# A change to a kernel

A Trainium2 kernel in raw Bass. Each change is traced through the code before it is run; then its result is given, and at the end why.

## The inputs

From the reference program:

~~~python
kernel_name = 'mk_flamingo_gated_d2_seqx_r8_a7bb2d'
~~~

The reference program's inputs, by name, type and shape:

~~~text
x: float32 [64, 64, 256]
ctx_2048: float32 [64, 64, 256]
g_xattn: float32 [2]
g_ffn: float32 [2]
L0_xattn_q_w: float32 [256, 2048]
L0_xattn_q_b: float32 [2048]
L0_xattn_k_w: float32 [256, 2048]
L0_xattn_k_b: float32 [2048]
L0_xattn_v_w: float32 [256, 2048]
L0_xattn_v_b: float32 [2048]
L0_xattn_ki_w: float32 [256, 2048]
L0_xattn_ki_b: float32 [2048]
L0_xattn_vi_w: float32 [256, 2048]
L0_xattn_vi_b: float32 [2048]
L0_xattn_o_w: float32 [2048, 256]
L0_xattn_o_b: float32 [256]
L0_xattn_nq_s: float32 [2048]
L0_xattn_nkt_s: float32 [2048]
L0_xattn_nki_s: float32 [2048]
L0_ffn_W: float32 [256, 256]
L0_ffn_b: float32 [256]
L0_ffn_lora_A: float32 [8, 16, 256]
L0_ffn_lora_B: float32 [8, 256, 16]
L0_ffn_gate_w: float32 [8, 256]
L0_ffn_gate_b: float32 [8]
L1_ffn_A: float32 [8, 64, 256]
L1_ffn_Bw: float32 [8, 256, 64]
L1_ffn_Wg: float32 [8, 256]
~~~

## The kernel

This version passes the check below. Parts that the changes do not touch are left out, as marked.

~~~python
from contextlib import ExitStack
from types import SimpleNamespace
import concourse.bass as bass
from concourse import mybir
F32 = mybir.dt.float32
F32R = mybir.dt.float32r
I32 = mybir.dt.int32
ALU = mybir.AluOpType
ACT = mybir.ActivationFunctionType
AXX = mybir.AxisListType.X
P = 128
BATCH, SEQ, D = 64, 64, 256
H, HD = 16, 128
INNER = H * HD
DC = D // P
NT = 4
GT = NT * P
NG = BATCH * SEQ // GT
# ... lines 19 to 25 left out
class Signal:
    def __init__(self, sem, per):
        self.sem, self.per = sem, per
    def wait(self, eng, g, i):
        value = g * self.per + (i + 1)
        if isinstance(g, int) and value <= 0:
            return
        eng.wait_ge(self.sem, value)
class Chain:
    def __init__(self, eng, sem):
        self.eng, self.sem, self.base, self.n = eng, sem, 0, 0
# ... lines 37 to 41 left out
    def wait(self):
        self.eng.wait_ge(self.sem, self.base + self.n)
# ... lines 44 to 57 left out
def moments(dve, chain, mean, var_eps, t, stats):
    chain.mark(dve.tensor_tensor(mean, stats[:, :, 1], stats[:, :, 4], ALU.add))
    chain.mark(dve.tensor_tensor(t, stats[:, :, 1], stats[:, :, 4], ALU.subtract))
# ... lines 61 to 72 left out
def shared_state(nc, stack):
    def sb(name, shape):
        return stack.enter_context(nc.sbuf_tensor(name, shape, F32))
    def sem(name):
        return stack.enter_context(nc.semaphore(name))
    return SimpleNamespace(
# ... lines 79 to 96 left out
        cin_in=Signal(sem("cin_in_rest"), 16))
# ... lines 98 to 106 left out
def first_attention(nc, shared, late, x, ctx, g_xattn, g_ffn, b0, gate_b, q_w, q_b, ki_w, ki_b, vi_w, vi_b, o_w, o_b, nq_s, nki_s, x1_dram):
# ... lines 108 to 116 left out
    with ExitStack() as stack:
        def sb(name, shape, dt=F32):
            return stack.enter_context(nc.sbuf_tensor(name, shape, dt))
        def sem(name):
            return stack.enter_context(nc.semaphore(name))
        def signal(name, per):
            return Signal(sem(name), per)
# ... lines 124 to 130 left out
        ident, xin, cin, xs, cs, xres, tg = (shared.ident, shared.tokens, shared.context, shared.xs, shared.cs,
# ... lines 132 to 162 left out
        logit = sb("logit", [P, NT, SEQ])
        expo = sb("expo", [P, NT, SEQ])
        prob = sb("prob", [P, NT, SEQ])
        rr = sb("rr", [P, NT, SEQ])
# ... lines 167 to 170 left out
        banks = [stack.enter_context(nc.psum_tensor(f"bank{i}", [P, 512], F32)) for i in range(8)]
# ... lines 172 to 187 left out
        cin_in = signal("cin_in", 16)
# ... lines 189 to 220 left out
        def weight_parts(i):
            n, c = NAMES[i]
            if n == "o":
                half = slice(c * H // 2, (c + 1) * H // 2)
# ... lines 225 to 227 left out
        def low_part(eng, i):
            hi, lo = weight_parts(i)
            eng.wait_ge(s_whi, i + 1)
            eng.tensor_tensor(lo, raw[i % RAW_SLOTS][:, :], hi.bitcast(F32), ALU.subtract).then_inc(s_wlo[i % 2], 1)
# ... lines 232 to 235 left out
        def _(sp):
            src = {"q": q_w, "k": ki_w, "v": vi_w}
            def view(t, g):
                return t[g] if isinstance(g, int) else t[bass.ds(g, 1)].rearrange("g p t d -> p (g t) d")
            def load_inputs(g):
                gr_read.wait(sp, g, -1)
                sp.dma_start(xin[:, :, :], view(x_t, g)).then_inc(xin_in.sem, 16)
                sp.dma_start(cin[:, :, :], view(c_t, g)).then_inc(cin_in.sem, 16)
            def store(g):
                x1_ready.wait(sp, g, 1)
                sp.dma_start(view(x1_dram, g), xres[:, :, :]).then_inc(x1_out.sem, 16)
            def load_rest():
                w0, a0, b0, a1, b1, gates = raw_weights(shared)
                lora_w, lora_a, lora_b, gate_w, exp_a, exp_b, wg1 = late
                gr_read.wait(sp, NG - 1, NT - 1)
                sp.dma_start(xin[:, :, :], view(x1_dram, 0)).then_inc(shared.x1_in.sem, 16)
                sp.dma_start(cin[:, :, :], view(c_t, 0)).then_inc(shared.cin_in.sem, 16)
                for n, v in enumerate((gate_w, wg1)):
                    sp.dma_start(gates[:, n, :], v).then_inc(shared.s_raw, 16)
                for o in range(2):
                    sp.dma_start(b1[:, o, :, :],
                                 exp_b[:, o * P:(o + 1) * P, :].rearrange("e p r -> p e r")).then_inc(shared.s_raw, 16)
                split_lo.wait(sp, NG - 1, 1)
                sp.dma_start(w0, lora_w.rearrange("(c p) d -> p c d", p=P)).then_inc(shared.s_raw, 16)
                sp.dma_start(a0, lora_a.rearrange("e r d -> (e r) d")).then_inc(shared.s_raw, 16)
                for o in range(2):
                    sp.dma_start(b0[:, o, :, :],
                                 lora_b[:, o * P:(o + 1) * P, :].rearrange("e p r -> p e r")).then_inc(shared.s_raw, 16)
                sp.dma_start(a1, exp_a.rearrange("e r d -> (e r) d").rearrange("(c p) d -> p c d", p=P)).then_inc(
                    shared.s_raw, 16)
            for j, v in enumerate((q_b, nq_s, nki_s, ki_b, vi_b)):
                sp.dma_start(vrow[j * H:(j + 1) * H, :], v.rearrange("(h d) -> h d", h=H)).then_inc(s_vec, 16)
            for i, (n, c) in enumerate(NAMES):
                slot = i % RAW_SLOTS
                if i >= RAW_SLOTS:
                    before = i - RAW_SLOTS
                    sp.wait_ge(s_wlo[before % 2], before // 2 + 1)
                    if before < 4:
                        sp.wait_ge(s_prep, 1 + tr_use(before // 2, before % 2, 3))
                if n == "o":
                    half = o_w.rearrange("(h p) d -> p h d", h=H)[:, c * H // 2:(c + 1) * H // 2, :]
                    sp.dma_start(raw[slot][:, :].rearrange("p (h d) -> p h d", d=D), half).then_inc(s_raw[slot], 16)
                else:
                    sp.dma_start(raw[slot][:, :], src[n][c * P:(c + 1) * P, :]).then_inc(s_raw[slot], 16)
                if i == 1:
                    load_inputs(0)
            def group(g, last):
                if not last:
                    load_inputs(g + 1)
                if not (isinstance(g, int) and g == 0):
                    store(g - 1)
                    x1_out.wait(sp, g - 1, 15)
                sp.dma_start(xres[:, :, :], view(x_t, g)).then_inc(xres_in.sem, 16)
            group(0, False)
            with sp.Fori(1, NG - 1) as g:
# ... lines 291 to 321 left out
        def _(act):
            act.wait_ge(s_gate, 32)
            act.activation(tg[:, :], tg[:, :], ACT.Tanh).then_inc(s_tanh, 1)
            def high_part(i):
                raw_in(act, i)
                act.activation(weight_parts(i)[0], raw[i % RAW_SLOTS][:, :], ACT.Copy).then_inc(s_whi, 1)
# ... lines 328 to 333 left out
            def transposed(g, t):
                tr_full.wait(act, g, t)
                act.activation(xs[:, :, t * P:(t + 1) * P],
                               tr_ps[:, 0:D].rearrange("p (c n) -> p c n", c=DC), ACT.Copy)
                act.activation(cs[:, :, t * P:(t + 1) * P],
                               tr_ps[:, D:2 * D].rearrange("p (c n) -> p c n", c=DC), ACT.Copy).then_inc(tr_read.sem, 1)
            def split(g):
                tr_read.wait(act, g, NT - 1)
                if isinstance(g, int) and g == 0:
# ... lines 343 to 346 left out
                act.activation(ct_hi[:, :, :], cs[:, :, :], ACT.Copy).then_inc(split_hi.sem, 1)
                act.activation(xt_hi[:, :, :], xs[:, :, :], ACT.Copy).then_inc(split_hi.sem, 1)
# ... lines 349 to 355 left out
            def project(g, h, j):
                pj_full.wait(act, g, 3 * h + j)
                bank = pj_ps[(3 * h + j) % 2]
                if j == 0:
                    act.activation(k_sb[:, h % 2, :], bank[:, :], ACT.Identity,
                                   bias=vecs[:, 3 * H + h:3 * H + h + 1]).then_inc(pj_read.sem, 1)
                elif j == 1:
                    t = 2 * (h % 2)
                    act.activation(v_sb[:, (h // 2) % 2, t:t + 2, :],
                                   bank[:, :].rearrange("p (t n) -> p t n", t=2), ACT.Copy).then_inc(pj_read.sem, 1)
                else:
                    act.activation(q_sb[:, :], bank[:, :], ACT.Identity, scale=qscale[:, h:h + 1],
# ... lines 368 to 405 left out
        def _(pe):
# ... lines 407 to 412 left out
            def bank():
                if use[0] >= PREP_BANKS:
                    pe.wait_ge(s_prepev, use[0] - PREP_BANKS + 1)
                use[0] += 1
                return banks[(use[0] - 1) % PREP_BANKS]
            def turn_weight(n):
                for c in range(DC):
                    i = 2 * n + c
                    raw_in(pe, i)
                    for f in range(4):
                        assert use[0] == tr_use(n, c, f)
                        b = bank()
# ... lines 425 to 429 left out
            def gram_matrix(n):
                pe.wait_ge(s_prepev, tr_use(n, DC - 1, 3) + 1)
                for c in range(DC):
                    b = bank()
# ... lines 434 to 437 left out
            def transposes(g, t):
                tr_read.wait(pe, g, t - 1)
                if t > 0 and not (isinstance(g, int) and g == 0):
                    gr_read.wait(pe, g, t - 1)
                if t == 0:
                    xn_ready.wait(pe, g, 0)
                    cin_in.wait(pe, g, 15)
                    rr_ready.wait(pe, g, -1)
                for s, src in enumerate((xin, cin)):
# ... lines 447 to 478 left out
            def scores(g, h):
                pj_read.wait(pe, g, 3 * h + 2)
                pt_ready.wait(pe, g, h + 1 - ATT_LAG)
                for t in range(NT):
                    for b in range(2):
                        s = slice(t * P + b * SEQ, t * P + (b + 1) * SEQ)
                        last = pe.matmul(at_ps[b * SEQ:(b + 1) * SEQ, t * SEQ:(t + 1) * SEQ],
                                         q_sb[:, s], k_sb[:, h % 2, s], start=True, stop=True)
                last.then_inc(qk_full.sem, 1)
            def output(g, h):
                ao_ready.wait(pe, g, h)
                for t in range(NT):
                    if h % H == 0 and t % 2 == 0:
                        x1_ready.wait(pe, g + h // H - 1, t // 2)
                    s = slice(t * P, (t + 1) * P)
# ... lines 494 to 500 left out
            def values(g, h):
                b = bank_for(g, 3 * h + 1)
                pair = slice((h - h % 2) * HD, (h - h % 2 + 2) * HD)
                for i in range(2):
                    t = 2 * (h % 2) + i
                    s = slice(t * P, (t + 1) * P)
# ... lines 507 to 510 left out
            def project(g, h, j):
# ... lines 512 to 515 left out
                cols = slice(h * HD, (h + 1) * HD)
                for c in range(DC):
                    last = three(b[:, :], (w_hi[n][:, c, cols], w_lo[n][:, c, cols]), (hi[:, c, :], lo[:, c, :]),
# ... lines 519 to 551 left out
            pe.transpose(bank()[:, 0:5 * H], vrow[:, :], ident[0:5 * H, 0:5 * H]).then_inc(s_prep, 1)
            pe.wait_ge(s_ones, 1)
            pe.wait_ge(s_chain, BSQ_READY)
            pe.matmul(bank()[:, 0:2 * H], ones[:, :], bsq[:, :, :].rearrange("p n h -> p (n h)"),
# ... lines 556 to 577 left out
        def _(dve):
# ... lines 579 to 614 left out
            def gram_sums(g, t):
                gr_full.wait(dve, g, t)
                for n, (b, src) in enumerate(((gr_ps, xin), (tr_ps, cin))):
# ... lines 618 to 620 left out
            def square_norms(g):
                gr_read.wait(dve, g, NT - 1)
                for n in range(2):
                    half = slice(n * NT, (n + 1) * NT)
# ... lines 625 to 635 left out
            def score_factors(g):
                rk_full.wait(dve, g, 0)
                for t in range(NT):
                    for b in range(2):
                        rows = slice(b * SEQ, (b + 1) * SEQ)
                        last = dve.tensor_scalar(rr[rows, t, :], tr_ps[rows, t * P + b * SEQ:t * P + (b + 1) * SEQ],
                                                 rqk[rows, t:t + 1], float(HD) ** -0.5, ALU.mult, ALU.mult)
                last.then_inc(rr_ready.sem, 1)
            def split(g):
                for n, (lo, hi, src) in enumerate(((ct_lo, ct_hi, cs), (xt_lo, xt_hi, xs))):
                    split_hi.wait(dve, g, n)
                    dve.tensor_tensor(lo[:, :, :], src[:, :, :], hi[:, :, :].bitcast(F32),
                                      ALU.subtract).then_inc(split_lo.sem, 1)
            def prob_copy(g, h):
                pt_full.wait(dve, g, h)
                for q in range(2):
                    for b in range(2):
                        src = at_ps[q * SEQ:(q + 1) * SEQ, 0:2 * P].rearrange("p (t s) -> p t s", t=2)
                        last = dve.tensor_copy(pt[b * SEQ:(b + 1) * SEQ, q::2, b * SEQ:(b + 1) * SEQ],
                                               src[:, :, b * SEQ:(b + 1) * SEQ])
                last.then_inc(pt_ready.sem, 1)
            def attn_lo(g, h):
                v = 4 * H + h % H
                ao_hi_ready.wait(dve, g, h)
                dve.scalar_tensor_tensor(out=ao_lo[:, :], in0=pv_ps[:, :], scalar=vecs[:, v:v + 1],
                                         in1=ao_hi[:, :].bitcast(F32), op0=ALU.add,
                                         op1=ALU.subtract).then_inc(ao_ready.sem, 1)
            def logits(g, h):
# ... lines 664 to 666 left out
                chain.link(dve.tensor_tensor(logit[:, :, :], at_ps[:, 0:NT * SEQ].rearrange("p (t l) -> p t l", t=NT),
                                             rr[:, :, :], ALU.mult))
                chain.link(dve.tensor_reduce(rmax[:, :], logit[:, :, :], AXX, ALU.max))
                dve.tensor_tensor(logit[:, :, :], logit[:, :, :],
                                  rmax[:, :].unsqueeze(2).to_broadcast([P, NT, SEQ]),
                                  ALU.subtract).then_inc(l_ready.sem, 1)
            def probabilities(g, h):
# ... lines 674 to 676 left out
                dve.tensor_tensor(prob[:, :, :], expo[:, :, :], rinv[:, :].unsqueeze(2).to_broadcast([P, NT, SEQ]),
                                  ALU.mult).then_inc(p_ready.sem, 1)
            def residual(g, i):
# ... lines 680 to 682 left out
                rows = xres[:, 2 * i:2 * i + 2, :].rearrange("p t d -> p (t d)")
                dve.scalar_tensor_tensor(out=rows, in0=o_ps[i][:, :], scalar=tg[:, 0:1], in1=rows,
# ... lines 685 to 734 left out
            weight_copies(1)
            low_part(dve, 2)
            low_part(dve, 4)
            gram_copies(1)
            dve.wait_ge(s_prepev, PREP_USES)
            dve.wait_ge(s_tanh, 1)
            dve.wait_ge(s_bias, 48)
            dve.tensor_scalar(obias[:, :], obias[:, :], tg[:, 0:1], None, ALU.mult).then_inc(s_obias, 1)
            dve.tensor_scalar(shared.bias0[:, :], shared.bias0[:, :], tg[:, 2:3], None, ALU.mult)
            low_part(dve, 6)
            gram_sums(0, 0)
            gram_sums(0, 1)
            split(0)
            gram_sums(0, 2)
            gram_sums(0, 3)
            square_norms(0)
            norm_factors(0)
            for h in range(H):
                if h == ATT_LAG:
                    dve.wait_ge(s_ptzero, 1)
                step(0, h, True, False)
            done = chain.n
            with dve.Fori(1, NG - 1) as g:
                chain.start(done + (g - 1) * CHAIN_PER)
                for h in range(H):
                    step(g, h, False, False)
                assert chain.n == CHAIN_PER, chain.n
            chain.start(done + (NG - 2) * CHAIN_PER)
            for h in range(H + ATT_LAG):
                step(NG - 1, h, False, True)
            for i in range(2):
                residual(NG - 1, i)
def remaining_layers(nc, shared, x1_dram, ctx, out):
    CHAIN_PER = 92
    LAG = {"A": 0, "B": 1, "C": 2}
    c_t = ctx.rearrange("b s d -> (b s) d").rearrange("(g t p) d -> g p t d", g=NG, p=P)
    out_t = out.rearrange("b s d -> (b s) d").rearrange("(g t p) d -> g p t d", g=NG, p=P)
    C0, C1 = E0 * R0, E1 * R1
    CT1 = C1 // P
    B_NT = 2 * NT
    with ExitStack() as stack:
        def sb(name, shape, dt=F32):
            return stack.enter_context(nc.sbuf_tensor(name, shape, dt))
        def sem(name):
            return stack.enter_context(nc.semaphore(name))
        def signal(name, per):
            return Signal(sem(name), per)
        def both(name, shape):
            return sb(name + "_hi", shape, F32R), sb(name + "_lo", shape, F32R)
        w0t = both("w0t", [P, DC, D])
        a0t = both("a0t", [P, DC, C0 + E0])
        b0t = both("b0t", [P, D])
        a1t = both("a1t", [P, DC, C1])
        g1t = both("g1t", [P, DC, E1])
        b1t = both("b1t", [P, CT1, D])
        raw_w0, raw_a0, raw_b0, raw_a1, raw_b1, raw_g = raw_weights(shared)
        ident, tg, bias0, gbias, prefer = shared.ident, shared.tg, shared.bias0, shared.gbias, shared.prefer
        tgh = sb("tgh", [P, 1])
        stats = sb("stats2", [P, NT, 6])
        mean = sb("mean2", [P, NT])
        var_eps = sb("var_eps2", [P, NT])
        ntmp = sb("ntmp2", [P, NT])
        rstd = [shared.rstd] + [sb(f"rstd{n}", [P, NT]) for n in (1, 2)]
        shift = [shared.shift] + [sb(f"shift{n}", [P, NT]) for n in (1, 2)]
        x1 = shared.tokens
        x1b = sb("x1b", [P, NT, D])
        xn1 = sb("xn1", [P, NT, D])
        xt1_f = sb("xt1_f", [P, DC, GT])
        xt1 = both("xt1", [P, DC, GT])
        xa = sb("xa", [P, NT, C0])
        lg0 = sb("lg0", [P, NT, E0])
        work = sb("work", [P, NT, E0])
        pick = [sb(f"pick{i}", [P, NT, E0]) for i in range(2)]
        top = sb("top", [P, 2, NT])
        best = sb("best", [P, NT])
        gexp = sb("gexp", [P, NT])
        gw = sb("gw", [P, 2, NT])
        gates = sb("gates", [P, NT, E0])
        xg = sb("xg", [P, NT, C0])
        xgt = both("xgt", [P, GT])
# ... lines 815 to 820 stand in the diff
        th = sb("th", [P, B_NT, DC, D])
        x3 = sb("x3", [P, NT, D])
        xn3 = sb("xn3", [P, NT, D])
        xt3_f = sb("xt3_f", [P, DC, GT])
        xt3 = both("xt3", [P, DC, GT])
        lg1 = sb("lg1", [P, NT, E1])
        ex1 = sb("ex1", [P, NT, E1])
        coef = sb("coef", [P, NT, E1])
        hm = sb("hm", [P, NT, C1])
        hmt_f = sb("hmt_f", [P, NT, CT1, P])
        hmt = both("hmt", [P, NT, CT1, P])
        result = sb("result", [P, NT, D])
        banks = [stack.enter_context(nc.psum_tensor(f"ban2k{i}", [P, 512], F32)) for i in range(8)]
        s_prep = sem("s_prep2")
        s_prep_hi = sem("s_prep_hi")
        s_prep_lo = sem("s_prep_lo")
        s_chain = sem("s_chain2")
        x1_in, cin_in = shared.x1_in, shared.cin_in
        out_sent = signal("out_sent", 16)
        x1b_ready = signal("x1b_ready", 1)
        scales = [shared.scales] + [signal(f"scales{n}", 1) for n in (1, 2)]
# ... lines 842 to 847 stand in the diff
        lg0_ready = signal("lg0_ready", 2)
        gap_ready = signal("gap_ready", 1)
        gexp_ready = signal("gexp_ready", 1)
        xg_ready = signal("xg_ready", 1)
        xgt_hi_ready = signal("xgt_hi_ready", 1)
        xgt_ready = signal("xgt_ready", 1)
        x2_ready = signal("x2_ready", 2)
        ct_ready = signal("ct_ready", 2)
        csum_ready = signal("csum_ready", 1)
        x2c_ready = signal("x2c_ready", 1)
        th_ready = signal("th_ready", B_NT)
        x3_ready = signal("x3_ready", 2)
        x3_copied = signal("x3_copied", 1)
        xt3_hi_ready = signal("xt3_hi_ready", 2)
        xt3_ready = signal("xt3_ready", 2)
        lg1_ready = signal("lg1_ready", 1)
        lg1_read = signal("lg1_read", 1)
        ex1_ready = signal("ex1_ready", 1)
        hm_ready = signal("hm_ready", NT)
        hmt_hi_ready = signal("hmt_hi_ready", NT)
        hmt_ready = signal("hmt_ready", NT)
        y_ready = signal("y_ready", 2)
        RING = [("xt1", range(2), "A", xt1_hi_ready), ("ct", range(2), "B", ct_ready),
                ("aff", range(B_NT // 2), "B", th_ready), ("xa", range(2), "A", lg0_ready),
                ("aff", range(B_NT // 2, B_NT - 3), "B", th_ready), ("xt3", range(2), "C", xt3_hi_ready),
                ("aff", range(B_NT - 3, B_NT), "B", th_ready), ("h", range(1), "C", hm_ready),
                ("lg", range(1), "C", lg1_read), ("h", range(1, 3), "C", hm_ready), ("xg", range(1), "A", xgt_ready),
                ("h", range(3, NT), "C", hm_ready), ("lora", range(2), "A", x2_ready),
                ("hm", range(NT), "C", hmt_hi_ready), ("att", range(2), "B", x3_ready),
                ("y", range(2), "C", y_ready)]
        full = {name: signal(f"{name}_full", js.stop) for name, js in {name: js for name, js, _, _ in RING}.items()}
        USES = [(name, i, part, read) for name, js, part, read in RING for i in js]
        PLACE = {(name, i): u for u, (name, i, _, _) in enumerate(USES)}
        assert len(USES) % len(banks) == 0
        def bank_of(name, i):
            return banks[PLACE[name, i] % len(banks)]
        def token_major(bank):
            return bank[:, :].rearrange("p (t c n) -> p t c n", t=2, c=DC)
        def feature_major(buf, i):
            return buf[:, :, 2 * i * P:2 * (i + 1) * P].rearrange("p c (t n) -> p t c n", t=2)
        block = stack.enter_context(nc.Block())
        @block.sync
        def _(sp):
            def at(t, g):
                return t[g] if isinstance(g, int) else t[bass.ds(g, 1)].rearrange("g p t d -> p (g t) d")
            def load_x1(g):
                xn1_ready.wait(sp, g - 1, 0)
# ... lines 895 to 901 stand in the diff
                y_ready.wait(sp, g, 1)
                sp.dma_start(at(out_t, g), result[:, :, :]).then_inc(out_sent.sem, 16)
            shared.x1_out.wait(sp, NG - 1, 15)
            load_x1(1)
            load_x1(2)
            load_ctx(1)
            load_x1(3)
            load_ctx(2)
            with sp.Fori(3, NG - 1) as i:
                load_x1(i + 1)
                store(i - 3)
                load_ctx(i)
            store(NG - 4)
            load_ctx(NG - 1)
            for g in range(NG - 3, NG):
                store(g)
            out_sent.wait(sp, NG - 1, 15)
        @block.gpsimd
        def _(pool):
            def biased(g):
                x1_in.wait(pool, g, 15)
                x2_ready.wait(pool, g - 1, 1)
                pool.tensor_tensor(x1b[:, :, :], x1[:, :, :], bias0[:, :].unsqueeze(1).to_broadcast([P, NT, D]),
                                   ALU.add).then_inc(x1b_ready.sem, 1)
            def low_parts(g, whole, parts, hi_ready, ready):
                for j in range(2):
# ... lines 928 to 933 stand in the diff
                if "B" in parts:
                    csum_ready.wait(pool, i - 1, 0)
                    x2_ready.wait(pool, i - 1, 1)
                    x3_ready.wait(pool, i - 2, 1)
                    pool.tensor_tensor(x2c[:, :, :], x2[:, :, :], csum[:, :].unsqueeze(2).to_broadcast([P, NT, D]),
# ... lines 939 to 944 stand in the diff
                        pool.tensor_tensor(lo, whole, hi.bitcast(F32), ALU.subtract).then_inc(hmt_ready.sem, 1)
# ... lines 946 to 957 stand in the diff
            return [
                ([(raw_w0[:, o, c * P:(c + 1) * P], P, c * D + o * P) for c in range(DC) for o in range(2)],
                 [(0, DC * D, [t[:, :, :].rearrange("p c d -> p (c d)") for t in w0t])]),
                ([(raw_a0[:, c * P:(c + 1) * P], P, c * C0) for c in range(DC)]
                 + [(raw_g[:, w, c * P:(c + 1) * P], E0, DC * C0 + (w * DC + c) * E0) for w in range(2) for c in range(DC)],
                 [(c * C0, C0, [t[:, c, 0:C0] for t in a0t]) for c in range(DC)]
                 + [(DC * C0 + c * E0, E0, [t[:, c, C0:C0 + E0] for t in a0t]) for c in range(DC)]
                 + [(DC * C0 + DC * E0, DC * E1, [t[:, :, :].rearrange("p c e -> p (c e)") for t in g1t])]),
                ([(raw_b0[:, o, :, :].rearrange("p e r -> p (e r)"), P, o * P) for o in range(2)],
                 [(0, D, [t[:, :] for t in b0t])]),
                *[([(raw_a1[:, r, c * P:(c + 1) * P], P, r * P) for r in range(CT1)],
                   [(0, C1, [t[:, c, :] for t in a1t])]) for c in range(DC)],
                *[([(raw_b1[:, o, 2 * k:2 * k + 2, :].rearrange("p e r -> p (e r)"), P, (k - k0) * D + o * P)
                    for k in (k0, k0 + 1) for o in range(2)],
                   [(0, 2 * D, [t[:, k0:k0 + 2, :].rearrange("p k d -> p (k d)") for t in b1t])])
                  for k0 in range(0, CT1, 2)],
            ]
        @block.scalar
        def _(act):
            def normalise(g, n, src, dst, ready):
                scales[n].wait(act, g, 0)
                for t in range(NT):
                    last = act.activation(dst[:, t, :], src[:, t, :], ACT.Identity, scale=rstd[n][:, t:t + 1],
                                          bias=shift[n][:, t:t + 1])
                last.then_inc(ready.sem, 1)
            def turned(g, name, whole, hi, ready):
                for i in range(2):
                    full[name].wait(act, g, i)
                    for dst in (whole, hi):
                        if dst is not None:
                            last = act.activation(feature_major(dst, i), token_major(bank_of(name, i)), ACT.Copy)
                    last.then_inc(ready.sem, 1)
            def sigmoids(g, js, live):
                for j in js if live else ():
                    full["aff"].wait(act, g, j)
                    act.activation(th[:, j, :, :].rearrange("p c d -> p (c d)"), bank_of("aff", j)[:, :], ACT.Tanh,
                                   scale=0.5 * float(SEQ) ** -0.5).then_inc(th_ready.sem, 1)
            def iteration(i, parts, last=False):
                a, b, c = i, i - 1, i - 2
                if "A" in parts:
                    turned(a, "xt1", xt1_f, xt1[0], xt1_hi_ready)
                if "B" in parts:
                    turned(b, "ct", ct, None, ct_ready)
                sigmoids(b, range(B_NT // 2), "B" in parts)
                if "C" in parts:
                    normalise(c, 2, x3, xn3, xn3_ready)
                if "A" in parts:
                    for k in range(2):
                        full["xa"].wait(act, a, k)
                        act.activation(xa[:, 2 * k:2 * k + 2, :],
                                       bank_of("xa", k)[:, 0:2 * (C0 + E0)].rearrange("p (t n) -> p t n", t=2)[:, :, 0:C0],
                                       ACT.Copy).then_inc(xa_ready.sem, 1)
                sigmoids(b, range(B_NT // 2, B_NT - 3), "B" in parts)
                if "C" in parts:
                    turned(c, "xt3", xt3_f, xt3[0], xt3_hi_ready)
                sigmoids(b, range(B_NT - 3, B_NT), "B" in parts)
                if "A" in parts and not last:
                    normalise(a + 1, 0, x1, xn1, xn1_ready)
                if "C" in parts:
                    out_sent.wait(act, c - 1, 15)
                    act.activation(result[:, :, :], x3[:, :, :], ACT.Copy).then_inc(x3_copied.sem, 1)
# ... lines 1019 to 1024 stand in the diff
                if "C" in parts:
                    lg1_ready.wait(act, c, 0)
                    act.activation(ex1[:, :, :], lg1[:, :, :], ACT.Exp).then_inc(ex1_ready.sem, 1)
                if "C" in parts:
                    for t in range(NT):
                        full["hm"].wait(act, c, t)
                        for dst in (hmt_f, hmt[0]):
                            end = act.activation(dst[:, t, :, :].rearrange("p k n -> p (k n)"), bank_of("hm", t)[:, :],
                                                 ACT.Copy)
# ... lines 1034 to 1039 stand in the diff
                for at, n, dst in parts:
                    end = act.activation(dst[0], banks[u][:, at:at + n], ACT.Copy)
                end.then_inc(s_prep_hi, 1)
            iteration(0, "A")
            iteration(1, "AB")
            with act.Fori(2, NG - 1) as i:
                iteration(i, "ABC")
            iteration(NG - 1, "ABC", last=True)
            iteration(NG, "BC")
            iteration(NG + 1, "C")
        @block.tensor
        def _(pe):
            def three(out, lhs, rhs, start, stop, **kw):
                pairs = [(0, 0), (0, 1), (1, 0)]
                for n, (a, b) in enumerate(pairs):
                    last = pe.matmul(out, lhs[a], rhs[b], start=start and n == 0, stop=stop and n == 2, **kw)
                return last
            pe.wait_ge(shared.s_raw, 9 * 16)
            for u, (blocks, _) in enumerate(prep_uses()):
                for src, rows, at in blocks:
                    last = pe.transpose(banks[u][:, at:at + rows], src, ident[0:rows, 0:rows])
                last.then_inc(s_prep, 1)
            pe.wait_ge(s_prep_lo, 2)
            AWAKE = {(0, "xg"): 14, (1, "aff"): 16, (1, "xg"): 10, (2, "aff"): 4, (NG + 1, "h"): 6}
            def take(i, parts, before, name, j):
                u = PLACE[name, j]
                for back in range(len(banks), 2 * len(USES), len(banks)):
                    v, it = (u - back) % len(USES), i - (0 if back <= u else (back - u - 1) // len(USES) + 1)
                    prev, k, part, read = USES[v]
                    if part in (parts if back <= u else before):
                        read.wait(pe, it - LAG[part], k)
                        break
                return banks[u % len(banks)]
            def stay_awake(i, name, bank):
                for _ in range(AWAKE.get((i, name), 0) if isinstance(i, int) else 0):
                    pe.matmul(bank[:, :], w0t[0][:, 0, 0:P], w0t[0][:, :, :].rearrange("p c d -> p (c d)"),
                              start=True, stop=True)
            def gate_logits(g, tiles):
                for t in tiles:
                    xt3_ready.wait(pe, g, t // 2)
                    s = slice(t * P, (t + 1) * P)
                    for c in range(DC):
                        last = three(bank_of("lg", 0)[:, t * E1:(t + 1) * E1], [h[:, c, s] for h in xt3],
                                     [h[:, c, :] for h in g1t], start=c == 0, stop=c == DC - 1)
                if t == NT - 1:
                    last.then_inc(full["lg"].sem, 1)
            def stage(name, js, g, i, parts, before):
                def bank(j):
                    return take(i, parts, before, name, j)
                def turned(j, src):
                    b = bank(j)
                    for t in range(2):
                        for c in range(DC):
                            last = pe.transpose(b[:, (t * DC + c) * P:(t * DC + c + 1) * P],
                                                src[:, 2 * j + t, c * P:(c + 1) * P], ident[:, :])
                    last.then_inc(full[name].sem, 1)
                if name == "xt1":
                    xn1_ready.wait(pe, g, 0)
                    for j in range(2):
                        turned(j, xn1)
                elif name == "ct":
                    cin_in.wait(pe, g, 15)
                    for j in range(2):
                        turned(j, cin)
                elif name == "xt3":
                    xn3_ready.wait(pe, g, 0)
                    for j in range(2):
                        turned(j, xn3)
# ... lines 1108 to 1119 stand in the diff
                        b = bank(j)
                        if j == 0:
                            stay_awake(i, name, b)
                        xt1_ready.wait(pe, g, j)
                        for t in range(2):
                            s = slice((2 * j + t) * P, (2 * j + t + 1) * P)
                            for c in range(DC):
                                last = three(b[:, t * (C0 + E0):(t + 1) * (C0 + E0)], [h[:, c, s] for h in xt1],
                                             [h[:, c, :] for h in a0t], start=c == 0, stop=c == DC - 1)
                        last.then_inc(full[name].sem, 1)
                elif name == "att":
                    for j in range(2):
                        ct_ready.wait(pe, g, j)
                        th_ready.wait(pe, g, 4 * j + 3)
                        b = bank(j)
                        for t in range(2):
                            for c in range(DC):
                                for h in range(2):
                                    tok = (2 * j + t) * P + h * SEQ
                                    last = pe.matmul(b[h * SEQ:(h + 1) * SEQ, t * D:(t + 1) * D],
                                                     ct[:, c, tok:tok + SEQ], th[:, 4 * j + 2 * t + h, c, :],
                                                     start=c == 0, stop=c == DC - 1)
                        last.then_inc(full[name].sem, 1)
                elif name == "xg":
                    b = bank(0)
                    stay_awake(i, name, b)
                    xg_ready.wait(pe, g, 0)
                    for t in range(NT):
                        last = pe.transpose(b[:, t * P:(t + 1) * P], xg[:, t, :], ident[:, :])
                    last.then_inc(full[name].sem, 1)
                elif name == "lora":
                    xgt_ready.wait(pe, g, 0)
                    for j in range(2):
                        b = bank(j)
                        for t in range(2):
                            s = slice((2 * j + t) * P, (2 * j + t + 1) * P)
                            dst = b[:, t * D:(t + 1) * D]
                            for c in range(DC):
                                three(dst, [h[:, c, s] for h in xt1], [h[:, c, :] for h in w0t],
                                      start=c == 0, stop=False)
                            last = three(dst, [h[:, s] for h in xgt], [h[:, :] for h in b0t], start=False, stop=True)
                        last.then_inc(full[name].sem, 1)
                elif name == "lg":
                    bank(0)
                    gate_logits(g, (0, 1))
                elif name == "h":
                    for t in js:
                        b = bank(t)
                        if t == 0:
                            stay_awake(i, name, b)
                        xt3_ready.wait(pe, g, t // 2)
                        s = slice(t * P, (t + 1) * P)
                        for c in range(DC):
                            last = three(b[:, :], [h[:, c, s] for h in xt3], [h[:, c, :] for h in a1t],
                                         start=c == 0, stop=c == DC - 1)
                        last.then_inc(full[name].sem, 1)
                        if t == 1:
                            gate_logits(g, (2, 3))
                elif name == "hm":
                    for t in range(NT):
                        hm_ready.wait(pe, g, t)
                        b = bank(t)
                        for k in range(CT1):
                            last = pe.transpose(b[:, k * P:(k + 1) * P], hm[:, t, k * P:(k + 1) * P], ident[:, :])
                        last.then_inc(full[name].sem, 1)
                elif name == "y":
                    for j in range(2):
                        b = bank(j)
                        for t in range(2):
                            hmt_ready.wait(pe, g, 2 * j + t)
                            for k in range(CT1):
                                last = three(b[:, t * D:(t + 1) * D], [h[:, 2 * j + t, k, :] for h in hmt],
                                             [h[:, k, :] for h in b1t], start=k == 0, stop=k == CT1 - 1)
                        last.then_inc(full[name].sem, 1)
            def iteration(i, parts, before):
                for name, js, part, _ in RING:
                    if part in parts:
                        if isinstance(i, int) and i == 0 and name == "xa":
                            pe.wait_ge(s_prep_lo, len(prep_uses()))
                        stage(name, js, i - LAG[part], i, parts, before)
            iteration(0, "A", "")
            iteration(1, "AB", "A")
# ... lines 1202 to 1205 left out
            iteration(NG + 1, "C", "BC")
        @block.vector
        def _(dve):
# ... lines 1209 to 1226 left out
            def context_sum(g):
                cin_in.wait(dve, g, 15)
                chain.link(dve.tensor_reduce(csum[:, :], cin[:, :, :], AXX, ALU.add))
                dve.tensor_scalar(csum[:, :], csum[:, :], tgh[:, 0:1], None, ALU.mult).then_inc(csum_ready.sem, 1)
            def mixture_gates(g):
# ... lines 1232 to 1242 left out
                dve.tensor_tensor(best[:, :], top[:, 1, :], top[:, 0, :], ALU.subtract).then_inc(gap_ready.sem, 1)
# ... lines 1244 to 1255 left out
            def expert_scale(g):
# ... lines 1257 to 1261 left out
                dve.tensor_tensor(lg1[:, :, :], coef[:, :, :], wide(top[:, 0, :]), ALU.subtract).then_inc(lg1_ready.sem, 1)
# ... lines 1263 to 1280 left out
            def iteration(i, parts, last=False):
                a, b, c = i, i - 1, i - 2
                if "B" in parts:
                    context_sum(b)
                if "A" in parts:
# ... lines 1286 to 1291 left out
                    dve.tensor_tensor(xgt[1][:, :], bank_of("xg", 0)[:, :], xgt[0][:, :].bitcast(F32),
                                      ALU.subtract).then_inc(xgt_ready.sem, 1)
                if "C" in parts:
                    expert_scale(c)
                    chosen_expert(c)
                if "A" in parts:
                    x1b_ready.wait(dve, a, 0)
                    x2c_ready.wait(dve, a - 1, 0)
# ... lines 1300 to 1302 left out
                if "B" in parts:
                    x2c_ready.wait(dve, b, 0)
# ... lines 1305 to 1308 left out
                if "C" in parts:
# ... lines 1310 to 1312 left out
            for u, (_, parts) in enumerate(prep_uses()):
                dve.wait_ge(s_prep_hi, u + 1)
                for at, n, dst in parts:
                    end = dve.tensor_tensor(dst[1], banks[u][:, at:at + n], dst[0].bitcast(F32), ALU.subtract)
                end.then_inc(s_prep_lo, 1)
            chain.wait()
            iteration(0, "A")
# ... lines 1320 to 1328 left out
            iteration(NG + 1, "C")
# ... lines 1330 to 1344 left out
def kernel(**inputs):
# ... lines 1346 to 1355 left out
    out = nc.dram_tensor("out_dram", (BATCH, SEQ, D), F32, kind="ExternalOutput").ap()
    build(nc, args, out)
    return _run(nc, [arrays], core_ids=[0]).results[0]["out_dram"]
~~~

## The check

Each version is built for the chip and then run in the instruction-level simulator with its race detector on. The run must end, and the outputs must be finite and agree with the reference within bounds. A version can fail by a data race, a semaphore race, a deadlock, NaN or inf, wrong values, a read of memory that it has not written, or a refusal by the build. The simulator fills memory that was never written with NaN and refuses most reads of bytes that still belong to an earlier tile.

## Change 1, to the kernel above

~~~diff
--- before.py
+++ after.py
@@ -815,6 +815,9 @@
         x2 = sb("x2", [P, NT, D])
         xn2 = sb("xn2", [P, NT, D])
         cin = shared.context
+        xn2_parts = [sb(f"xn2_parts{h}", [P, NT, D], F32R) for h in range(2)]
+        cin_hi = [sb(f"cin_hi{h}", [P, NT, D], F32R) for h in range(2)]
+        cin_lo = sb("cin_lo", [P, NT, D], F32R)
         ct = sb("ct", [P, DC, GT])
         csum = sb("csum", [P, NT])
         x2c = sb("x2c", [P, NT, D])
@@ -842,6 +845,10 @@
         xn1_ready = signal("xn1_ready", 1)
         xn2_ready = signal("xn2_ready", 1)
         xn3_ready = signal("xn3_ready", 1)
+        xn2_hi_ready = signal("xn2_hi_ready", 2)
+        xn2_lo_ready = signal("xn2_lo_ready", 4)
+        chi_ready = signal("chi_ready", 1)
+        clo_ready = signal("clo_ready", 2)
         xt1_hi_ready = signal("xt1_hi_ready", 2)
         xt1_ready = signal("xt1_ready", 2)
         xa_ready = signal("xa_ready", 2)
@@ -895,7 +902,8 @@
                 x1b_ready.wait(sp, g - 1, 0)
                 sp.dma_start(x1[:, :, :], at(x1_dram, g)).then_inc(x1_in.sem, 16)
             def load_ctx(g):
-                th_ready.wait(sp, g - 1, B_NT - 1)
+                ct_ready.wait(sp, g - 1, 1)
+                clo_ready.wait(sp, g - 1, 1)
                 csum_ready.wait(sp, g - 1, 0)
                 sp.dma_start(cin[:, :, :], at(c_t, g)).then_inc(cin_in.sem, 16)
             def store(g):
@@ -928,6 +936,28 @@
                     hi_ready.wait(pool, g, j)
                     hi, lo = [feature_major(h, j) for h in parts]
                     pool.tensor_tensor(lo, feature_major(whole, j), hi.bitcast(F32), ALU.subtract).then_inc(ready.sem, 1)
+            def context_low(g):
+                chi_ready.wait(pool, g, 0)
+                th_ready.wait(pool, g - 1, B_NT - 1)
+                for h in range(2):
+                    rows = slice(h * SEQ, (h + 1) * SEQ)
+                    pool.tensor_tensor(cin_lo[rows, :, :], cin[rows, :, :], cin_hi[h][rows, :, :].bitcast(F32),
+                                       ALU.subtract).then_inc(clo_ready.sem, 1)
+                    clo_ready.wait(pool, g, h)
+            def xn2_low(g):
+                if isinstance(g, int) and g == NG - 1:
+                    hmt_ready.wait(pool, g - 2, NT - 1)
+                else:
+                    x1b_ready.wait(pool, g + 1, 0)
+                for i in range(2):
+                    xn2_hi_ready.wait(pool, g, i)
+                    for h in range(2):
+                        rows, other = slice(h * SEQ, (h + 1) * SEQ), slice((1 - h) * SEQ, (2 - h) * SEQ)
+                        tiles = slice(2 * i, 2 * i + 2)
+                        pool.tensor_tensor(xn2_parts[h][other, tiles, :], xn2[rows, tiles, :],
+                                           xn2_parts[h][rows, tiles, :].bitcast(F32),
+                                           ALU.subtract).then_inc(xn2_lo_ready.sem, 1)
+                        xn2_lo_ready.wait(pool, g, 2 * i + h)
             def iteration(i, parts):
                 if "A" in parts:
                     low_parts(i, xt1_f, xt1, xt1_hi_ready, xt1_ready)
@@ -939,6 +969,12 @@
                                        ALU.add).then_inc(x2c_ready.sem, 1)
                 if "C" in parts:
                     low_parts(i - 2, xt3_f, xt3, xt3_hi_ready, xt3_ready)
+                    xt3_ready.wait(pool, i - 2, 1)
+                if "A" in parts:
+                    xt1_ready.wait(pool, i, 1)
+                    x2c_ready.wait(pool, i - 1, 0)
+                    context_low(i)
+                if "C" in parts:
                     for t in range(NT):
                         hmt_hi_ready.wait(pool, i - 2, t)
                         hi, lo, whole = [h[:, t, :, :].rearrange("p k n -> p (k n)") for h in (*hmt, hmt_f)]
@@ -946,12 +982,16 @@
             biased(0)
             iteration(0, "A")
             biased(1)
+            xn2_low(0)
             iteration(1, "AB")
             biased(2)
+            xn2_low(1)
             with pool.Fori(2, NG - 1) as i:
                 iteration(i, "ABC")
                 biased(i + 1)
+                xn2_low(i)
             iteration(NG - 1, "ABC")
+            xn2_low(NG - 1)
             iteration(NG, "BC")
             iteration(NG + 1, "C")
         def prep_uses():
@@ -1019,6 +1059,12 @@
                 if "A" in parts:
                     gap_ready.wait(act, a, 0)
                     act.activation(gexp[:, :], best[:, :], ACT.Exp).then_inc(gexp_ready.sem, 1)
+                    cin_in.wait(act, a, 15)
+                    for h in range(2):
+                        rows, other = slice(h * SEQ, (h + 1) * SEQ), slice((1 - h) * SEQ, (2 - h) * SEQ)
+                        act.activation(cin_hi[h][rows, :, :], cin[rows, :, :], ACT.Copy)
+                        end = act.activation(cin_hi[h][other, :, :], cin[rows, :, :], ACT.Copy)
+                    end.then_inc(chi_ready.sem, 1)
                 if "A" in parts:
                     full["xg"].wait(act, a, 0)
                     act.activation(xgt[0][:, :], bank_of("xg", 0)[:, :], ACT.Copy).then_inc(xgt_hi_ready.sem, 1)
@@ -1034,6 +1080,12 @@
                         end.then_inc(hmt_hi_ready.sem, 1)
                 if "A" in parts:
                     normalise(a, 1, x2, xn2, xn2_ready)
+                    for k in range(2):
+                        xn2_ready.wait(act, a, 0)
+                        for h in range(2):
+                            rows, tiles = slice(h * SEQ, (h + 1) * SEQ), slice(2 * k, 2 * k + 2)
+                            end = act.activation(xn2_parts[h][rows, tiles, :], xn2[rows, tiles, :], ACT.Copy)
+                        end.then_inc(xn2_hi_ready.sem, 1)
             normalise(0, 0, x1, xn1, xn1_ready)
             for u, (_, parts) in enumerate(prep_uses()):
                 act.wait_ge(s_prep, u + 1)
@@ -1108,12 +1160,17 @@
                 elif name == "aff":
                     if js.start == 0:
                         stay_awake(i, name, bank(0))
-                    xn2_ready.wait(pe, g, 0)
+                        chi_ready.wait(pe, g, 0)
+                        clo_ready.wait(pe, g, 1)
                     for j in js:
-                        b, t, rows = bank(j), j // 2, slice(j % 2 * SEQ, (j % 2 + 1) * SEQ)
+                        b, t, h, rows = bank(j), j // 2, j % 2, slice(j % 2 * SEQ, (j % 2 + 1) * SEQ)
+                        xn2_lo_ready.wait(pe, g, j // 4 * 2 + h)
                         for c in range(DC):
-                            last = pe.matmul(b[:, c * D:(c + 1) * D], xn2[rows, t, c * P:(c + 1) * P], cin[rows, t, :],
-                                             start=True, stop=True)
+                            cols = slice(c * P, (c + 1) * P)
+                            pe.matmul(b[:, c * D:(c + 1) * D], xn2_parts[h][:, t, cols], cin_hi[h][:, t, :],
+                                      start=True, stop=False)
+                            last = pe.matmul(b[:, c * D:(c + 1) * D], xn2_parts[h][rows, t, cols], cin_lo[rows, t, :],
+                                             start=False, stop=True)
                         last.then_inc(full[name].sem, 1)
                 elif name == "xa":
                     for j in range(2):
~~~

### Trace

1. Hunks in order.
 - Allocations: five [P, NT, D] F32R tiles, namely `xn2_parts` ×2, `cin_hi` ×2 and `cin_lo`.
 - Signals: `xn2_hi_ready` (per 2), `xn2_lo_ready` (4), `chi_ready` (1), `clo_ready` (2).
 - Sync: `load_ctx` replaces the `th_ready` wait with `ct_ready` and `clo_ready`.
 - Pool: `context_low` and `xn2_low` are defined and placed in the iterations.
 - Scalar: `cin_hi` copies after `gexp`, and `xn2_parts` high copies after `normalise(a, 1, ...)`.
 - Tensor: `aff` becomes one K=128 matmul plus one K=64 matmul, and its `xn2_ready` wait becomes waits on `chi`, `clo` and `xn2_lo`.

2. Space. Each new tile is 4·256·4 = 4096 B per partition, 20 KiB in all. The printed tiles of `remaining_layers` (C0=128, C1=512) come to: weights 24 KiB; x1b, xn1, xt1_f, xt1 20; xa, xg 4; xgt 4; x2, xn2 8; ct, x2c 8; th 16; x3, xn3 8; xt3_f, xt3 12; hm 8; hmt_f 8; hmt 16; result 4. That is about 140 KiB, so 160 with the new ones. The printed shared pieces (tokens, context, xs, cs, xres) add 20 KiB. Even with separate raw weights (about 12 KiB) this is near 192 KiB against about 208. The shared declarations are left out, so the total stays an estimate with room to spare.

3. Arithmetic for h=1: rows 64..127, other 0..63. `xn2_parts[1][64:128]` holds hi(x), and `[0:64]` holds lo(x) from `xn2[64:128]`. `cin_hi[1]` holds hi(c) in both halves, the lower one copied from `cin[64:128]`. K=128 gives hi·hi + lo·hi, and the K=64 matmul adds hi·lo. This is the same three-term product as `three`. Every byte the K=128 matmul reads has a writer.

4. PSUM. Per j, c=0 runs start=True then start=False on columns 0..255, then c=1 starts on 256..511. The second start clears the bank's bits, but group c=0 is already closed and its data stays. Could the K=128 and K=64 writes collide as different row tiles? The K=64 tile shares its rows with the K=128 matmul, and the Trainium skill's PSUM page describes the collision for different row tiles of one tiling mode. Within one j only one half is used, so disjoint row tiles do not meet within one j, and before another j reuses the bank `take` waits for the read of its previous use.

5. Operand legality. Pool operands are all in SBUF; start partitions are 0 or 64; its two inputs share rows. Its output in `xn2_low` starts 64 partitions away. The GPSIMD page warns that consecutive Pool instructions are no barrier between cores; each new Pool write is followed by a self wait (`xn2_lo_ready.wait(pool, g, 2 * i + h)`, `clo_ready.wait(pool, g, h)`). The skill does not state a rule for shifted Pool outputs. Matmul operands pair F32R with F32R, with matching start partitions; both are written as F32R.

6. `xn2_lo_ready` values. Pool increments in order (i,h): 1,2,3,4 for g=0. PE waits index `j // 4 * 2 + h`: j=0→1, j=1→2, j=4→3, j=7→4. j=0..3 use t=0,1 (i=0), j=4..7 use t=2,3. For g=3, j=7 waits 16; for g=7, 32. Correct.

7. WAR on `xn2_parts`. Scalar writes group a at the end of iteration a. Earlier in that iteration all `sigmoids(b, ...)` waited `full["aff"]` of a-1, so PE has finished reading. Pool writes the other half after `xn2_hi_ready.wait(pool, g, i)`, which comes later still. `xn2` itself: scalar rewrites it after aff(a-1), whose PE side waited for the Pool's last read. Scalar reading its own `xn2` is held by `xn2_ready.wait(act, a, 0)`.

8. WAR on `cin_hi` and `cin_lo`. `cin_hi` is rewritten by scalar after the last sigmoid of a-1. `cin_lo` is rewritten after `th_ready.wait(pool, g - 1, B_NT - 1)`: g=0 gives value 0 and returns, g=1 gives 8.

9. Is `cin` reloaded too early? Readers of group g: PE `ct` transposes, covered by `ct_ready`; the DVE sum, covered by `csum_ready`; scalar copies, covered by `chi_ready`, which Pool waits before `clo`; Pool, covered by `clo_ready` index 1. `aff` no longer reads `cin`. The same waits order the next DMA increment after every `cin_in` wait of group g, so no wait can mix DMAs.

10. What did the removed PE wait on `xn2_ready` cover? DVE may overwrite x2(a) after lora(a), and PE lora(a) follows aff(a-1). That stage still waits `xn2_lo`, hence `xn2_hi`, hence the scalar read of x2(a-1). The chain survives.

11. Deadlock, first trips. Pool iteration 0: `x2c_ready` at -1 returns; `context_low(0)` needs `chi`(0), which needs `cin_in` 16 from `load_rest`. Then `biased(1)` needs x1(1) and x2(0), neither of which needs cin. `xn2_low(0)` waits x1b value 2, just produced, then scalar's high parts. Scalar iteration 1 waits `cin_in` 32: sync issues `load_x1(2)` after xn1(1) and x1b(1), then `load_ctx(1)` after ct(0), clo(0), csum(0), all earlier than scalar's wait or on other engines ahead of it.

12. Middle trip i=4. Scalar waits cin(4). Sync trip 4: `load_x1(5)` needs xn1(4) and x1b(4) from iteration 3 and the following `biased(4)`; `store(1)` needs y(1), produced in iteration 3; `load_ctx(4)` needs ct(3) and csum(3) from the start of iteration 4, and clo(3) from iteration 3. Pool holds its hmt work behind `context_low(4)`, but scalar reaches `chi` before its hm stage, and its earlier waits (xt1, ct, aff, xa, xt3, scales, out_sent(1), gap) need nothing from that hmt work. PE aff(3) needs `xn2_low(3)`, which precedes Pool iteration 4. No cycle.

13. Last trips. NG=8: `load_ctx(7)` follows `store(4)`; y(4) belongs to iteration 6. `xn2_low(7)` waits hmt of group 5, finished in Pool iteration 7. Iterations 8 and 9 run no A, and aff(7) in iteration 8 has its parts. Symbolic trips 2..6 wait x1b at i+1, just incremented by `biased(i + 1)`.

14. Left-out DVE and PE loop lines are not judged. The riskiest new access is the early reload of `cin`; `clo_ready.wait(sp, g - 1, 1)` with the `ct_ready` and `csum_ready` waits closes it. The shifted Pool output and the F32R K=64 tile are the residual legality doubts. No fault was found, so the forecast is a pass.

Verdict before the run: it passes the check (chance of passing: 82 in 100).

### Result

The version passed the check.

## Why change 1 passed

A near version failed with a data race:

~~~text
RaceCondition: Serialization hazard (Pool instruction with Q7 core 4 writing SBUF partitions 64-79 then Pool instruction with Q7 core 0 writing SBUF partitions 64-79): the earlier instruction is Pool instruction #40 and engine Pool is only synchronized with Pool instructions through #39 when the current instruction issues; two Q7 cores both reading, or both writing, the same 16 SBUF partitions at the same time can corrupt data and hang the Pool engine (seen on trn2 hardware). Make the Pool engine wait for the earlier instruction's completion before it issues the current one.
Earlier instruction:
[cut]
~~~

From that version to this one:

~~~diff
--- before.py
+++ after.py
@@ -946,4 +946,8 @@
                     clo_ready.wait(pool, g, h)
             def xn2_low(g):
+                if isinstance(g, int) and g == NG - 1:
+                    hmt_ready.wait(pool, g - 2, NT - 1)
+                else:
+                    x1b_ready.wait(pool, g + 1, 0)
                 for i in range(2):
                     xn2_hi_ready.wait(pool, g, i)
@@ -966,5 +970,8 @@
                 if "C" in parts:
                     low_parts(i - 2, xt3_f, xt3, xt3_hi_ready, xt3_ready)
+                    xt3_ready.wait(pool, i - 2, 1)
                 if "A" in parts:
+                    xt1_ready.wait(pool, i, 1)
+                    x2c_ready.wait(pool, i - 1, 0)
                     context_low(i)
                 if "C" in parts:
~~~

The weak place is the Pool engine. Several of the new half-tile instructions have an operand that starts at partition 64, and there core 0 works on partitions 64-79. A full-tile instruction has core 4 there. Both cores may be active at once unless Pool waits for the earlier completion; program order does not supply this.

The near version lacked the waits before the half-tile work. Its message has core 4 writing 64-79, then core 0 writing the same partitions, with #40 unwaited. The pair is likely `biased(g + 1)`, which writes all of `x1b`, then `xn2_low` with h=0, which writes `xn2_parts[0][other, ...]` from partition 64.

`x1b_ready.wait(pool, g + 1, 0)` closes that. For the last group no `biased` follows, so `hmt_ready.wait(pool, g - 2, NT - 1)` waits on the last Pool write of iteration NG-1. Before `context_low`, the waits on `xt3_ready`, `xt1_ready` and `x2c_ready` cover the full-tile instructions; its h=1 half again puts core 0 on 64-79, though the self wait after its h=0 half already stood before that half in the near version. Inside both helpers, a self wait follows each instruction, which also protects the next full-tile one.

The hazard comes from the message; the rule on counting cores from the operand's start partition is read from its placing both core 4 and core 0 on 64-79. The GPSIMD page adds that consecutive Pool instructions are not a barrier.

On a chip. No chip run of this version is shown, and a pass in the simulator leaves that open.

The trace in hindsight. The forecast was right, but the deciding risk was only partly reached. Step 5 found the self waits after each new instruction, yet did not ask which cores the preceding full-tile instruction uses. Steps 11 and 13 met the `x1b_ready` and `hmt_ready` waits only as deadlock questions.

Step 11 is false in "neither of which needs cin": x2(0) needs `lora`, hence `xgt_ready`, hence scalar's `xgt_hi_ready` copy, which stands after `cin_in.wait(act, a, 15)`. No cycle follows, since `load_rest` issues that load.

Step 14 is false in calling the early reload of `cin` the riskiest access.

Step 2 rested on left-out shared declarations. The pass settles for the checker step 5's shifted Pool output and step 14's K=64 operand.

To carry over. When Pool instructions starting at partition 64 are added beside full-tile ones, map cores from each operand's start partition and check that Pool waits for the preceding instruction's completion before the first, as well as after each.
